# A change to a kernel

A Trainium2 kernel in raw Bass. Each change is traced through the code before it is run; then its result is given, and at the end why.

## The inputs

The reference program's inputs, by name, type and shape:

~~~text
x: float32 [8, 128, 256]
ctx_1024: float32 [8, 128, 128]
fside_BxSx2_0: float32 [8, 128, 2]
g_xattn: float32 [2]
g_ffn: float32 [2]
L0_xattn_Wq: float32 [256, 2048]
L0_xattn_Wk: float32 [128, 2048]
L0_xattn_Wv: float32 [128, 2048]
L0_xattn_Wo: float32 [2048, 256]
L0_xattn_gq: float32 [128]
L0_xattn_gk: float32 [128]
L0_ffn_W_up: float32 [1024, 256]
L0_ffn_W_gate: float32 [1024, 256]
L0_ffn_W_down: float32 [256, 1024]
L1_xattn_Wq: float32 [256, 256]
L1_xattn_Wkv: float32 [128, 512]
L1_xattn_Wout: float32 [256, 256]
L1_xattn_bout: float32 [256]
L1_ffn_gate_w: float32 [8, 256]
L1_ffn_w_gate: float32 [8, 256, 176]
L1_ffn_w_up: float32 [8, 256, 176]
L1_ffn_w_down: float32 [8, 176, 256]
~~~

## The kernel

This version passes the check below. Parts that the changes do not touch are left out, as marked.

~~~python
import math
from contextlib import ExitStack
import concourse.bass as bass
from concourse import mybir
F32 = mybir.dt.float32
F32R = mybir.dt.float32r
F16 = mybir.dt.float16
U32 = mybir.dt.uint32
ALU = mybir.AluOpType
ACT = mybir.ActivationFunctionType
AX = mybir.AxisListType
P = 128
GROUPS = 4
HG = 4
BANK = 512
def is_batch(b, batches):
    return not isinstance(b, int) or 0 <= b < batches
def is_step(i, n):
    return isinstance(i, int) and i == n
def wait_ge(engine, semaphore, value):
    if not isinstance(value, int) or value > 0:
        engine.wait_ge(semaphore, value)
def back(b, g, n):
    return (b, g - n) if g >= n else (b - 1, g - n + GROUPS)
def build(nc, io):
    B, S, D = io["x"].shape
    C = io["ctxT"].shape[0]
    INNER = io["Wq0"].shape[1]
    KT = D // P
    E0 = io["WuT"].shape[1]
    ET = E0 // P
    assert S == P and C == P and INNER == GROUPS * BANK and E0 == 2 * BANK and KT == 2
    SLOTS = B * GROUPS
    EX, _, CH = io["e_gate"].shape
# ... lines 35 to 39 left out
    with ExitStack() as ctx:
# ... lines 41 to 44 left out
        bank = [ctx.enter_context(nc.psum_tensor(f"bank{n}", [P, BANK], F32)) for n in range(8)]
        q_bank, k_bank, v_bank, tq_bank, tk_bank, s_bank, o_bank, y_bank = bank
        X = sb("X", [P, B, D])
        W1h = sb("W1h", [P, GROUPS, 4, BANK], F32R)
        W1l = sb("W1l", [P, GROUPS, 4, BANK], F32R)
        Woh = sb("Woh", [P, INNER // P, D], F32R)
        Wol = sb("Wol", [P, INNER // P, D], F32R)
        T = sb("T", [P, 3, 4 * BANK], F32R)
# ... lines 53 to 63 left out
        half_up = sb("half_up", [P, 1])
# ... lines 65 to 71 left out
        xn = sb("xn", [P, 2, D])
        xaT = sb("xaT", [P, 2, D], F32R)
        cT = sb("cT", [P, 2, P], F32R)
# ... lines 75 to 78 left out
        QT = sb("QT", [P, 2, BANK])
        KTr = sb("KTr", [P, 2, BANK])
        V = sb("V", [P, GROUPS, BANK])
# ... lines 82 to 85 left out
        PT = sb("PT", [P, BANK])
        OTh = sb("OTh", [P, 2, BANK], F32R)
        OTl = sb("OTl", [P, 2, BANK], F32R)
        xfT = sb("xfT", [P, 2, D], F32R)
        H = sb("H", [P, 2, BANK])
        HTh = sb("HTh", [P, 2, BANK], F32R)
        HTl = sb("HTl", [P, 2, BANK], F32R)
# ... lines 93 to 113 left out
        stage_hi, stage_lo = sem("stage_hi"), sem("stage_lo")
        consts, gains_done, gates_done = sem("consts"), sem("gains_done"), sem("gates_done")
        wsum_done, wtot_done, wscale_done = sem("wsum_done"), sem("wtot_done"), sem("wscale_done")
        low_done, sign_done = sem("low_done"), sem("sign_done")
        stats_done, aggr_done, eps_done, rstd_done, xn_done = (sem(n) for n in (
            "stats_done", "aggr_done", "eps_done", "rstd_done", "xn_done"))
        fstats_done, faggr_done, feps_done, frstd_done, fxn_done = (sem(n) for n in (
            "fstats_done", "faggr_done", "feps_done", "frstd_done", "fxn_done"))
        xt_done, xt_hi, xt_lo, c_hi, c_lo = (sem(n) for n in ("xt_done", "xt_hi", "xt_lo", "c_hi", "c_lo"))
        q_proj, k_proj, v_proj, sq_done, ss_done, ms_done, rs_done = (sem(n) for n in (
            "q_proj", "k_proj", "v_proj", "sq_done", "ss_done", "ms_done", "rs_done"))
        q_scaled, k_scaled, v_saved, tq_done, tk_done, qt_saved, kt_saved = (sem(n) for n in (
            "q_scaled", "k_scaled", "v_saved", "tq_done", "tk_done", "qt_saved", "kt_saved"))
        s_done, mx_done, sub_done, exp_done, sum_done, rinv_done, norm_done = (sem(n) for n in (
            "s_done", "mx_done", "sub_done", "exp_done", "sum_done", "rinv_done", "norm_done"))
        pt_done, pt_saved, o_done, o_hi, o_lo, w_done, res_done = (sem(n) for n in (
            "pt_done", "pt_saved", "o_done", "o_hi", "o_lo", "w_done", "res_done"))
        ft_done, ft_hi, ft_lo, up_done, gate_done, tanh_done, act_done, hid_done = (sem(n) for n in (
            "ft_done", "ft_hi", "ft_lo", "up_done", "gate_done", "tanh_done", "act_done", "hid_done"))
        ht_done, ht_hi, ht_lo, down_done, fres_done = (sem(n) for n in (
# ... lines 134 to 201 left out
        WO, TERN = GROUPS, GROUPS + 2
# ... lines 203 to 217 left out
        def _(e):
# ... lines 219 to 221 left out
            def load1(n, s, done):
                if n == 0:
                    for name, w in (("q", "Wq1"), ("kv", "Wkv1"), ("out", "Wout1"), ("route", "gwT")):
                        src = io[w].rearrange("(t p) n -> p t n", p=P)
                        size = src.shape[1] * src.shape[2]
                        e.dma_start(s[:, place[name]:place[name] + size].rearrange("p (t n) -> p t n", n=src.shape[2]),
                                    src).then_inc(done, 16)
                elif n <= EX // 2:
                    for m, w in enumerate(("e_gate", "e_up")):
                        for kt in range(KT):
                            a = (2 * m + kt) * 2 * CH
                            src = io[w][2 * n - 2:2 * n, kt * P:(kt + 1) * P, :].rearrange("e p f -> p e f")
                            e.dma_start(s[:, a:a + 2 * CH].rearrange("p (e f) -> p e f", f=CH), src).then_inc(done, 16)
                else:
                    a, z = ((0, 6), (6, F2 // P))[n - 1 - EX // 2]
                    src = io["e_down"].rearrange("e f d -> (e f) d").rearrange("(t p) d -> p t d", p=P)
                    e.dma_start(s[:, 0:(z - a) * D].rearrange("p (t d) -> p t d", d=D), src[:, a:z, :])\
                     .then_inc(done, 64)
            def load(c):
                s = stage[:, c % 2, :]
                if c >= 2:
                    if c - 2 < TERN:
                        e.wait_ge(stage_lo, c - 1)
                    elif c - 2 < CHUNKS:
                        e.wait_ge(sign_done, c - 2 - TERN + 1)
                    else:
                        e.wait_ge(stage_lo, TERN + c - 2 - CHUNKS + 1)
                if c < WO:
                    cols = slice(c * BANK, (c + 1) * BANK)
                    for kt in range(KT):
                        e.dma_start(s[:, kt * BANK:(kt + 1) * BANK],
                                    io["Wq0"][kt * P:(kt + 1) * P, cols]).then_inc(stage_in[c % 2], 16)
                    e.dma_start(s[:, 2 * BANK:3 * BANK], io["Wk0"][:, cols]).then_inc(stage_in[c % 2], 16)
                    e.dma_start(s[:, 3 * BANK:4 * BANK], io["Wv0"][:, cols]).then_inc(stage_in[c % 2], 16)
# ... lines 256 to 287 left out
        def _(e):
# ... lines 289 to 296 left out
            def ln_rstd(b, n, aggr, eps, done, used):
# ... lines 298 to 301 left out
                e.tensor_tensor(rstd[:, n:n + 1], var[:, n:n + 1], neg_half[:, 0:1], ALU.pow).then_inc(done, 1)
            ln_rstd(0, 0, aggr_done, eps_done, rstd_done, xn_done)
            def slot(i, g):
                if g == 2 and is_batch(i - 1, B):
                    ln_rstd(i - 1, 1, faggr_done, feps_done, frstd_done, fxn_done)
                if is_batch(i, B):
                    t = GROUPS * i + g
                    e.wait_ge(ss_done, 2 * t + 2)
                    wait_ge(e, q_scaled, t)
                    wait_ge(e, k_scaled, t)
                    e.tensor_scalar(rs[:, :], ss[:, :], 1.0 / P, 1e-5, ALU.mult, ALU.add).then_inc(ms_done, 1)
                    e.wait_ge(ms_done, t + 1)
                    e.tensor_tensor(rs[:, :], rs[:, :], neg_half[:, :], ALU.pow).then_inc(rs_done, 1)
                b, h = back(i, g, 1)
                if is_batch(b, B):
                    t = GROUPS * b + h
                    e.wait_ge(rinv_done, t + 1)
                    e.tensor_tensor(Pr[:, :, :], Pr[:, :, :],
                                    rinv[:, :].unsqueeze(2).to_broadcast([P, HG, P]), ALU.mult)\
# ... lines 321 to 324 left out
            def ln_rstd2(b, n, aggr, eps, done, used):
# ... lines 326 to 329 left out
                e.tensor_tensor(rstd[:, n:n + 1], var[:, n:n + 1], neg_half[:, 0:1], ALU.pow).then_inc(done, 1)
# ... lines 331 to 337 left out
            def weigh(b, c):
# ... lines 339 to 342 left out
                e.tensor_tensor(v, v, w_te[:, 2 * c:2 * c + 2].unsqueeze(2).to_broadcast([P, 2, CH]), ALU.mult)\
# ... lines 344 to 346 left out
            e.wait_ge(fres_done, B)
# ... lines 348 to 370 left out
                        add_bias(i + 1)
                if g == 3 and is_batch(i - 1, B):
                    weigh(i - 1, 2)
            batches(e, slot2)
        @block.scalar
        def _(e):
            def split_chunk_hi(c):
                chunk_ready(e, c)
                dst = W1h[:, c, :, :] if c < WO else \
                    Woh[:, (c - WO) * 8:(c - WO + 1) * 8, :]
                e.activation(dst, stage[:, c % 2, :].rearrange("p (t n) -> p t n", n=dst.shape[2]), ACT.Copy)\
                 .then_inc(stage_hi, 1)
            def prep(b):
# ... lines 384 to 390 stand in the diff
            split_chunk_hi(0)
            prep(0)
            def slot(i, g):
                t = GROUPS * i + g
                if is_batch(i, B):
                    e.wait_ge(q_proj, t + 1)
                    wait_ge(e, tq_done, t)
                    e.activation(Qs[:, :, :], q_bank[:, :].rearrange("p (h d) -> p h d", h=HG), ACT.Square)\
                     .then_inc(sq_done, 1)
                    e.wait_ge(k_proj, t + 1)
                    wait_ge(e, tk_done, t)
                    e.activation(Ks[:, :, :], k_bank[:, :].rearrange("p (h d) -> p h d", h=HG), ACT.Square)\
                     .then_inc(sq_done, 1)
                    e.wait_ge(v_proj, t + 1)
                    wait_ge(e, o_done, t - 3)
                    e.activation(V[:, g, :], v_bank[:, :], ACT.Copy).then_inc(v_saved, 1)
                if is_step(i, 0):
                    for c in SPLITS[g]:
                        split_chunk_hi(c)
                b, h = back(i, g, 2)
                if is_batch(b, B):
                    u = GROUPS * b + h
                    e.wait_ge(o_done, u + 1)
                    wait_ge(e, w_done, u - 1)
                    e.activation(OTh[:, h % 2, :], o_bank[:, :], ACT.Copy).then_inc(o_hi, 1)
                b, h = back(i, g, 1)
                if is_batch(b, B):
                    u = GROUPS * b + h
# ... lines 419 to 429 stand in the diff
                        if half == 0 and is_step(b, 0):
# ... lines 431 to 444 stand in the diff
                    e.activation(QT[:, g % 2, :], tq_bank[:, :], ACT.Copy).then_inc(qt_saved, 1)
                    e.wait_ge(tk_done, t + 1)
                    if is_step(i, 0) and g == 0:
# ... lines 448 to 455 stand in the diff
                hi, lo, src = layer1_chunk(n)
                e.activation(hi, src, ACT.Copy).then_inc(stage_hi, 1)
            def c_inputs(b):
                e.activation(cT[:, 0, :], ctxT[:, b, :], ACT.Copy).then_inc(c_chi, 1)
                e.wait_ge(c_turned, b + 1)
                e.activation(xaT[:, 0, :], m1[:, 0:D], ACT.Copy).then_inc(c_xhi, 1)
            def c_save(b):
                e.wait_ge(qkv_done, b + 1)
                e.activation(qk[:, 0:D], m1[:, D:2 * D], ACT.Copy)
                e.activation(qk[:, D:2 * D], m2[:, 0:D], ACT.Copy).then_inc(qk_saved, 1)
                wait_ge(e, va_done, b)
                e.activation(Vn, m2[:, D:2 * D], ACT.Copy).then_inc(vn_saved, 1)
            def c_stack(b):
# ... lines 469 to 472 left out
                e.activation(SQ[:, :, 0:2, :], r3[:, 0].unsqueeze(2).to_broadcast(two), ACT.Copy).then_inc(stack_hi, 1)
                e.activation(SK[:, :, 0:3:2, :], r3[:, 1].unsqueeze(2).to_broadcast(two), ACT.Copy)\
                 .then_inc(stack_hi, 1)
            def exp_group(b, j):
                e.wait_ge(st_done, SG * b + j + 1)
                wait_ge(e, av_done, SG * b + j - 3)
                e.activation(E2[:, j % 4, :], s_banks[j % 2][:, :], ACT.Exp, scale=float(D1) ** -0.5)\
                 .then_inc(e_done, 1)
            def ot2_save(b):
                e.wait_ge(ot2_done, b + 1)
                e.activation(OT2[0], m1[:, 0:D], ACT.Copy).then_inc(ot2_hi, 1)
            def d_inputs(b):
                e.wait_ge(d_turned, b + 1)
                wait_ge(e, u2_done, 4 * b)
                e.activation(xfT[:, 0, :], m1[:, 0:D], ACT.Copy).then_inc(d_xhi, 1)
# ... lines 488 to 490 left out
            def tanh_chunk(b, c):
# ... lines 492 to 497 left out
                e.activation(H2[:, c * 2 * CH:(c + 1) * 2 * CH], g_bank[:, 0:2 * CH], ACT.Tanh, scale=0.5)\
                 .then_inc(g_tanh, 1)
            def ht_hi2(b, c):
# ... lines 501 to 503 left out
                e.activation(HT2[0][:, a * P:z * P], m3[:, 0:(z - a) * P], ACT.Copy).then_inc(h2t_hi, 1)
            e.wait_ge(ang_done, 1)
            e.activation(trig[:, :, :, :, :], ang[:, :, :, :, :], ACT.Sin).then_inc(trig_done, 1)
            e.wait_ge(fres_done, B)
# ... lines 508 to 512 left out
            def slot2(i, g):
# ... lines 514 to 519 left out
                if g == 1:
                    if is_batch(i, B):
                        e.wait_ge(t1_saved, 2 * i + 2)
                        wait_ge(e, st_done, SG * i)
                        e.activation(KT2.rearrange("p t q -> p (t q)"), KT1.rearrange("p t q -> p (t q)"), ACT.Copy)\
# ... lines 525 to 564 left out
        def _(e):
            def split_chunk_lo(c):
                e.wait_ge(stage_hi, c + 1)
                dst, hi = (W1l[:, c, :, :], W1h[:, c, :, :]) if c < WO else \
                    (Wol[:, (c - WO) * 8:(c - WO + 1) * 8, :], Woh[:, (c - WO) * 8:(c - WO + 1) * 8, :])
                e.tensor_tensor(dst, stage[:, c % 2, :].rearrange("p (t n) -> p t n", n=dst.shape[2]),
                                hi.bitcast(F32), ALU.subtract).then_inc(stage_lo, 1)
            def signs(n):
                c = TERN + n
                w, t = stage[:, c % 2, :], T[:, n, :]
# ... lines 575 to 578 left out
                e.tensor_scalar(wscale[:, n:n + 1], y_sum[:, n:n + 1], 1.0 / (4 * BANK * P), 1e-8,
                                ALU.mult, ALU.add).then_inc(low_done, 1)
                e.wait_ge(low_done, 4 * n + 1)
                e.tensor_scalar(th[:, n:n + 1], wscale[:, n:n + 1], 0.5, None, ALU.mult).then_inc(low_done, 1)
                e.tensor_scalar(nth[:, n:n + 1], wscale[:, n:n + 1], -0.5, None, ALU.mult).then_inc(low_done, 1)
                e.wait_ge(low_done, 4 * n + 3)
                e.tensor_scalar(t, w, nth[:, n:n + 1], None, ALU.is_lt).then_inc(low_done, 1)
                e.wait_ge(low_done, 4 * n + 4)
                e.scalar_tensor_tensor(out=t, in0=w, scalar=th[:, n:n + 1], in1=t.bitcast(F32),
                                       op0=ALU.is_gt, op1=ALU.subtract).then_inc(sign_done, 1)
            y_sum = v_bank[:, D:D + 3]
            def ln_stats(b, n, stats_sem, aggr_sem, src):
                wait_ge(e, (rstd_done, frstd_done)[n], b)
                e.bn_stats(stats[:, n, :], src).then_inc(stats_sem, 1)
                e.wait_ge(stats_sem, b + 1)
                e.bn_aggr(mv[:, n, :], stats[:, n, :]).then_inc(aggr_sem, 1)
            def ln_apply(b, n, rstd_sem, done, src, turned):
                e.wait_ge(rstd_sem, b + 1)
                wait_ge(e, turned, b)
                e.tensor_scalar(xn[:, n, :], src, mv[:, n, 0:1], rstd[:, n:n + 1], ALU.subtract, ALU.mult)\
                 .then_inc(done, 1)
            def prep(b):
                e.wait_ge(c_hi, b + 1)
# ... lines 602 to 608 stand in the diff
            e.wait_ge(small_in, 64)
            e.tensor_tensor(gqk[:, :], gains[:, 0:1], gains[:, 1:2], ALU.mult).then_inc(gains_done, 1)
            ln_apply(0, 0, rstd_done, xn_done, X[:, 0, :], xt_done)
            split_chunk_lo(0)
            prep(0)
            def slot(i, g):
                t = GROUPS * i + g
                if g == 2 and is_batch(i - 1, B):
                    b = i - 1
                    e.wait_ge(w_done, GROUPS * b + GROUPS)
                    e.scalar_tensor_tensor(out=X[:, b, :], in0=y_bank[:, 0:D], scalar=tgates[:, 0:1],
                                           in1=X[:, b, :], op0=ALU.mult, op1=ALU.add).then_inc(res_done, 1)
                    e.wait_ge(res_done, b + 1)
# ... lines 622 to 628 left out
                if is_step(i, 0):
                    for c in SPLITS[g]:
                        split_chunk_lo(c)
                if g == 2 and is_batch(i - 1, B):
                    b = i - 1
                    ln_apply(b, 1, frstd_done, fxn_done, X[:, b, :], ft_done)
                b, h = back(i, g, 1)
                if is_batch(b, B):
                    u = GROUPS * b + h
                    sc = s_bank[:, :].rearrange("p (h k) -> p h k", h=HG)
                    e.wait_ge(s_done, u + 1)
# ... lines 640 to 642 left out
                    e.tensor_tensor(Pr[:, :, :], sc, mx[:, :].unsqueeze(2).to_broadcast([P, HG, P]),
                                    ALU.subtract).then_inc(sub_done, 1)
                if is_batch(i, B):
                    e.wait_ge(rs_done, t + 1)
                    e.tensor_tensor(Qs[:, :, :], q_bank[:, :].rearrange("p (h d) -> p h d", h=HG),
                                    rs[:, 0:HG].unsqueeze(2).to_broadcast([P, HG, P]), ALU.mult)\
                     .then_inc(q_scaled, 1)
                    e.tensor_tensor(Ks[:, :, :], k_bank[:, :].rearrange("p (h d) -> p h d", h=HG),
                                    rs[:, HG:2 * HG].unsqueeze(2).to_broadcast([P, HG, P]), ALU.mult)\
                     .then_inc(k_scaled, 1)
                b, h = back(i, g, 2)
                if is_batch(b, B):
                    e.wait_ge(o_hi, GROUPS * b + h + 1)
                    e.tensor_tensor(OTl[:, h % 2, :], o_bank[:, :], OTh[:, h % 2, :].bitcast(F32),
                                    ALU.subtract).then_inc(o_lo, 1)
                b, h = back(i, g, 1)
                if is_batch(b, B):
                    u = GROUPS * b + h
# ... lines 661 to 665 left out
                if g == 2 and is_batch(i, B) and is_batch(i + 1, B):
                    if is_step(i, 0):
                        e.wait_ge(x_in[1], 16)
                    ln_stats(i + 1, 0, stats_done, aggr_done, X[:, i + 1, :])
                if g == 3 and is_batch(i, B) and is_batch(i + 1, B):
                    ln_apply(i + 1, 0, rstd_done, xn_done, X[:, i + 1, :], xt_done)
                if is_step(i, 1) and g < 2:
                    signs(g)
                if is_step(i, 1) and g == 2:
                    signs(2)
                    e.tensor_scalar(half_up[:, :], wscale[:, 0:1], 0.5, None, ALU.mult).then_inc(wscale_done, 1)
                    e.tensor_tensor(ffn_scale[:, 0:1], wscale[:, 1:2], wscale[:, 2:3], ALU.mult)\
                     .then_inc(wscale_done, 1)
                    e.wait_ge(wscale_done, 2)
# ... lines 680 to 706 stand in the diff
                    if is_step(b, 0):
                        e.wait_ge(wscale_done, 3)
                    e.scalar_tensor_tensor(out=X[:, b, :], in0=v_bank[:, 0:D], scalar=ffn_scale[:, 0:1],
                                           in1=X[:, b, :], op0=ALU.mult, op1=ALU.add).then_inc(fres_done, 1)
                if g == 3 and is_batch(i, B) and is_batch(i + 1, B):
                    prep(i + 1)
                b, h = back(i, g, 1)
                if is_batch(b, B):
# ... lines 715 to 720 stand in the diff
                hi, lo, src = layer1_chunk(n)
                e.tensor_tensor(lo, src, hi.bitcast(F32), ALU.subtract).then_inc(stage_lo, 1)
            def lnc_stats(b):
                wait_ge(e, c_rstd, b)
                e.bn_stats(stats[:, 0, :], X[:, b, :]).then_inc(c_stats, 1)
                e.wait_ge(c_stats, b + 1)
                e.bn_aggr(mv[:, 0, :], stats[:, 0, :]).then_inc(c_aggr, 1)
            def c_inputs(b):
                e.wait_ge(c_rstd, b + 1)
                wait_ge(e, c_turned, b)
                e.tensor_scalar(xn[:, 0, :], X[:, b, :], mv[:, 0, 0:1], rstd[:, 0:1], ALU.subtract, ALU.mult)\
                 .then_inc(c_xn, 1)
                e.wait_ge(c_chi, b + 1)
                e.tensor_tensor(cT[:, 1, :], ctxT[:, b, :], cT[:, 0, :].bitcast(F32), ALU.subtract)\
                 .then_inc(c_clo, 1)
                e.wait_ge(c_xhi, b + 1)
                e.tensor_tensor(xaT[:, 1, :], m1[:, 0:D], xaT[:, 0, :].bitcast(F32), ALU.subtract)\
                 .then_inc(c_xlo, 1)
            def rope(b):
# ... lines 740 to 744 left out
                e.tensor_tensor(r[:, :, :, 0], x[:, :, :, 1],
                                s_[:, :, 0].unsqueeze(1).to_broadcast(four), ALU.mult).then_inc(rope_a, 1)
                e.tensor_tensor(r[:, :, :, 1], x[:, :, :, 0],
                                s_[:, :, 1].unsqueeze(1).to_broadcast(four), ALU.mult).then_inc(rope_a, 1)
                e.wait_ge(rope_a, 2 * b + 2)
                q3 = qk.rearrange("p (h d) -> p h d", d=D1)
                e.tensor_tensor(q3, q3, cos8[:, b, :].unsqueeze(1).to_broadcast([P, 2 * H1, D1]), ALU.mult)\
# ... lines 752 to 756 left out
                e.tensor_tensor(SQ[:, :, 2, :], r3[:, 0], SQ[:, :, 0, :], ALU.subtract).then_inc(stack_lo, 1)
                e.tensor_tensor(SK[:, :, 1, :], r3[:, 1], SK[:, :, 0, :], ALU.subtract).then_inc(stack_lo, 1)
# ... lines 759 to 771 left out
            def split_max(b):
                e.wait_ge(smax_done, SG * b + SG)
                e.tensor_scalar(SQ[:, :, 3, 0], Mx[:, :], 1.0 / 64, None, ALU.mult).then_inc(m_split, 1)
                e.wait_ge(m_split, 4 * b + 1)
                e.scalar_tensor_tensor(out=Mr[:, :], in0=Mx[:, :], scalar=1.0 / 64, in1=SQ[:, :, 3, 0],
                                       op0=ALU.mult, op1=ALU.subtract).then_inc(m_split, 1)
# ... lines 778 to 780 left out
                e.tensor_tensor(SQ[:, :, 3, 2], Mr[:, :], SQ[:, :, 3, 1], ALU.subtract).then_inc(m_split, 1)
# ... lines 782 to 785 left out
            def attn_norm(b):
# ... lines 787 to 791 left out
                e.tensor_tensor(On.rearrange("p (h c) -> p h c", h=H1), ov[:, :, 0:D1],
                                rz[:, :].unsqueeze(2).to_broadcast([P, H1, D1]), ALU.mult).then_inc(on_done, 1)
            def attn_out(b):
                e.wait_ge(ot2_hi, b + 1)
                e.tensor_tensor(OT2[1], m1[:, 0:D], OT2[0].bitcast(F32), ALU.subtract).then_inc(ot2_lo, 1)
                e.wait_ge(w2_done, b + 1)
                e.wait_ge(bias_added, b + 1)
                e.scalar_tensor_tensor(out=X[:, b, :], in0=m1[:, D:2 * D], scalar=tgates[:, 1:2],
                                       in1=X[:, b, :], op0=ALU.mult, op1=ALU.add).then_inc(cres_done, 1)
# ... lines 801 to 814 left out
            def route(b):
                n = 12 * b
                def step(k, ins):
                    ins.then_inc(route_step, 1)
# ... lines 819 to 834 left out
            def hidden(b, c):
                cols = slice(c * 2 * CH, (c + 1) * 2 * CH)
                n = 4 * b + c
                e.wait_ge(g_tanh, n + 1)
                e.scalar_tensor_tensor(out=H2[:, cols], in0=H2[:, cols], scalar=1.0, in1=g_bank[:, 0:2 * CH],
                                       op0=ALU.add, op1=ALU.mult).then_inc(g_act, 1)
                e.wait_ge(g_act, n + 1)
                e.wait_ge(u2_done, n + 1)
                e.tensor_tensor(H2[:, cols], H2[:, cols], u_bank[:, 0:2 * CH], ALU.mult).then_inc(h2_done, 1)
            def ht_lo2(b, c):
                a, z = CHUNK_TILES[c]
                e.wait_ge(h2t_hi, 4 * b + c + 1)
                e.tensor_tensor(HT2[1][:, a * P:z * P], m3[:, 0:(z - a) * P], HT2[0][:, a * P:z * P].bitcast(F32),
                                ALU.subtract).then_inc(h2t_lo, 1)
            def d_out(b):
                e.wait_ge(dn_done, b + 1)
                e.scalar_tensor_tensor(out=X[:, b, :], in0=m3[:, 0:D], scalar=tgates[:, 3:4],
                                       in1=X[:, b, :], op0=ALU.mult, op1=ALU.add).then_inc(dres_done, 1)
            def angles():
                n = [0]
                def step(ins):
                    n[0] += 1
                    ins.then_inc(ang_step, 1)
# ... lines 858 to 867 left out
                step(e.scalar_tensor_tensor(out=ang_flat, in0=turns[:, :], scalar=-(2 * math.pi - 6.28125),
                                            in1=ang_flat, op0=ALU.mult, op1=ALU.add))
# ... lines 870 to 877 left out
                step(e.tensor_scalar(s8[:, :, :, 0], s3, -1.0, None, ALU.mult))
            angles()
            e.wait_ge(fres_done, B)
# ... lines 881 to 931 left out
                    if is_batch(i, B) and is_batch(i + 1, B):
                        t1_save(i + 1)
            batches(e, slot2)
        @block.tensor
        def _(e):
            def three(out, lh, ll, rh, rl, start, stop):
                e.matmul(out, lh, rh, start=start, stop=False)
                e.matmul(out, lh, rl, start=False, stop=False)
                return e.matmul(out, ll, rh, start=False, stop=stop)
            def turn(out_bank, src, n, done):
                for k in range(n):
                    ins = e.transpose(out_bank[:, k * P:(k + 1) * P], src(k), ident[:, :])
# ... lines 944 to 1078 stand in the diff
                    wait_ge(e, pt_saved, u)
                    turn(tq_bank, lambda k: Pr[:, k, :], HG, pt_done)
            batches(e, slot)
            def c_turn(b):
                e.wait_ge(c_xn, b + 1)
                if b is not None:
                    wait_ge(e, route_step, 12 * (b - 2) + 1)
                turn(m1, lambda k: xn[:, 0, k * P:(k + 1) * P], KT, c_turned)
            def c_project(b):
                e.wait_ge(c_xlo, b + 1)
                e.wait_ge(c_clo, b + 1)
                wait_ge(e, t2_saved, b)
                for kt in range(KT):
                    wh, wl = w2("q", kt, D)
                    three(m1[:, D:2 * D], xaT[:, 0, kt * P:(kt + 1) * P], xaT[:, 1, kt * P:(kt + 1) * P],
                          wh, wl, kt == 0, kt == KT - 1)
                wh, wl = w2("kv", 0, 2 * D)
                three(m2[:, :], cT[:, 0, :], cT[:, 1, :], wh, wl, True, True).then_inc(qkv_done, 1)
            def t1(b):
# ... lines 1098 to 1100 left out
                for stack, out in ((SQ, m1), (SK, m2)):
                    flat = stack.rearrange("p h s d -> p (h s d)")
                    for k in range(SG):
                        ins = e.transpose(out[:, :].bitcast(F16)[:, k * P:(k + 1) * P],
                                          flat[:, k * P:(k + 1) * P], ident16[:, :])
                ins.then_inc(t1_done, 1)
            def t2(b):
                e.wait_ge(m_split, 4 * b + 4)
                flat = SQ.rearrange("p h s d -> p (h s d)")
                for k in range(SG):
                    ins = e.transpose(m2[:, :].bitcast(F16)[:, k * P:(k + 1) * P],
                                      flat[:, k * P:(k + 1) * P], ident16[:, :])
                ins.then_inc(t2_done, 1)
            def score_group(b, j):
# ... lines 1115 to 1119 left out
                rows = slice(32 * (j % HG), 32 * (j % HG) + 24)
                for k in range(HG):
                    tile = HG * (j // HG) + k
                    ins = e.matmul(s_banks[j % 2][:, k * P:(k + 1) * P], QT1[rows, tile, :], KT1[rows, tile, :],
                                   start=True, stop=True)
                ins.then_inc(sc_done, 1)
            def shifted_group(b, j):
# ... lines 1127 to 1131 left out
                rows = slice(32 * (j % HG), 32 * (j % HG) + 32)
                for k in range(HG):
                    tile = HG * (j // HG) + k
                    ins = e.matmul(s_banks[j % 2][:, k * P:(k + 1) * P], KT2[rows, tile, :], QT2[rows, tile, :],
                                   start=True, stop=True)
                ins.then_inc(st_done, 1)
            def av_group(b, j):
# ... lines 1139 to 1142 left out
                for k, h in enumerate(heads(j)):
                    ins = e.matmul(ov_bank[:, 9 * h:9 * h + 9], E2[:, j % 4, k * P:(k + 1) * P], Va[:, h, :],
                                   start=True, stop=True)
                ins.then_inc(av_done, 1)
            def attn_out(b):
                e.wait_ge(on_done, b + 1)
                turn(m1, lambda k: On[:, k * P:(k + 1) * P], KT, ot2_done)
                e.wait_ge(ot2_lo, b + 1)
                for kt in range(KT):
                    wh, wl = w2("out", kt, D)
                    ins = three(m1[:, D:2 * D], OT2[0][:, kt * P:(kt + 1) * P], OT2[1][:, kt * P:(kt + 1) * P],
                                wh, wl, kt == 0, kt == KT - 1)
                ins.then_inc(w2_done, 1)
# ... lines 1156 to 1158 left out
            def logits(b):
                e.wait_ge(d_xlo, b + 1)
                for kt in range(KT):
                    wh, wl = w2("route", kt, EX)
                    ins = three(m1[:, D:D + EX], xfT[:, 0, kt * P:(kt + 1) * P], xfT[:, 1, kt * P:(kt + 1) * P],
                                wh, wl, kt == 0, kt == KT - 1)
                ins.then_inc(route_done, 1)
            def expert_chunk(b, c):
                wait_ge(e, h2_done, 4 * b + c)
                for m, (out, done) in enumerate(((g_bank, g2_done), (u_bank, u2_done))):
                    for kt in range(KT):
                        wh, wl = w2("exp", 4 * c + 2 * m + kt, 2 * CH)
                        ins = three(out[:, 0:2 * CH], xfT[:, 0, kt * P:(kt + 1) * P], xfT[:, 1, kt * P:(kt + 1) * P],
                                    wh, wl, kt == 0, kt == KT - 1)
                    ins.then_inc(done, 1)
# ... lines 1174 to 1180 left out
            def down(b):
                e.wait_ge(h2t_lo, 4 * b + 4)
                for k in range(F2 // P):
                    cols = slice(k * P, (k + 1) * P)
                    ins = three(m3[:, 0:D], HT2[0][:, cols], HT2[1][:, cols], woh[:, k * D:(k + 1) * D],
                                wol[:, k * D:(k + 1) * D], k == 0, k == F2 // P - 1)
                ins.then_inc(dn_done, 1)
            e.wait_ge(fres_done, B)
            e.wait_ge(consts, 5 + EX + 4)
            e.wait_ge(stage_lo, TERN + L1_CHUNKS)
# ... lines 1191 to 1263 left out
def kernel(**inputs):
# ... lines 1265 to 1269 left out
    for name, source in INS.items():
# ... lines 1271 to 1273 left out
        io[name] = nc.dram_tensor(f"in_{name}", a.shape, mybir.dt.from_np(a.dtype), kind="ExternalInput").ap()
    shape = np.asarray(inputs["x"]).shape
    io["out"] = nc.dram_tensor("out_x", shape, F32, kind="ExternalOutput").ap()
    build(nc, io)
    return run_bass_kernel_spmd(nc, [arrays], core_ids=[0]).results[0]["out_x"]
~~~

## The check

Each version is built for the chip and then run in the instruction-level simulator with its race detector on. The run must end, and the outputs must be finite and agree with the reference within bounds. A version can fail by a data race, a semaphore race, a deadlock, NaN or inf, wrong values, a read of memory that it has not written, or a refusal by the build. The simulator fills memory that was never written with NaN and refuses most reads of bytes that still belong to an earlier tile. The race detector takes semaphore waits and drains, with what follows from them, as order. Queue order serves between TensorE's matmuls and transposes, except in the row-tile case below; on another engine it does not order a compute instruction's write after an earlier compute instruction's read, whatever the distance. It also counts as data races, when nothing orders them, two engines on one PSUM bank and 32-partition quadrant, reads included; two matmuls from different row tiles of one tiling mode into one bank and quadrant; and two Pool instructions in which different Q7 cores both read or both write the same 16 partitions, the cores being counted from each operand's start partition. A wait on an engine's compute instruction covers its earlier compute instructions. Most reads of SBUF or PSUM bytes last written under another tensor's name are refused, padding included.

## Change 1, to the kernel above

~~~diff
--- before.py
+++ after.py
@@ -384,7 +384,7 @@
                 wait_ge(e, v_proj, GROUPS * b)
                 e.activation(cT[:, 0, :], ctxT[:, b, :], ACT.Copy).then_inc(c_hi, 1)
                 e.wait_ge(xt_done, b + 1)
-                e.activation(xaT[:, 0, :], v_bank[:, 0:D], ACT.Copy).then_inc(xt_hi, 1)
+                e.activation(xaT[:, 0, :], tk_bank[:, 0:D], ACT.Copy).then_inc(xt_hi, 1)
             e.wait_ge(small_in, 64)
             e.activation(tgates[:, :], gates[:, :], ACT.Tanh).then_inc(gates_done, 1)
             e.wait_ge(ctx_in, 16)
@@ -419,11 +419,6 @@
                     e.wait_ge(sub_done, u + 1)
                     e.activation(Pr[:, :, :], Pr[:, :, :], ACT.Exp, scale=float(P) ** -0.5)\
                      .then_inc(exp_done, 1)
-                if g == 2 and is_batch(i - 1, B):
-                    b = i - 1
-                    e.wait_ge(ft_done, b + 1)
-                    wait_ge(e, gate_done, 2 * b)
-                    e.activation(xfT[:, 0, :], tk_bank[:, 0:D], ACT.Copy).then_inc(ft_hi, 1)
                 for half, (fg, lag) in enumerate(((3, 1), (0, 2))):
                     b = i - lag
                     if g == fg and is_batch(b, B):
@@ -431,14 +426,8 @@
                             e.wait_ge(wscale_done, 1)
                         e.wait_ge(up_done, 2 * b + half + 1)
                         wait_ge(e, ht_done, 2 * b + half - 1)
-                        e.activation(H[:, half, :], k_bank[:, :], ACT.Tanh, scale=half_up[:, 0:1])\
+                        e.activation(H[:, half, :], v_bank[:, :], ACT.Tanh, scale=half_up[:, 0:1])\
                          .then_inc(tanh_done, 1)
-                for half, fg in enumerate((0, 1)):
-                    b = i - 2
-                    if g == fg and is_batch(b, B):
-                        e.wait_ge(ht_done, 2 * b + half + 1)
-                        wait_ge(e, down_done, b)
-                        e.activation(HTh[:, half, :], tk_bank[:, :], ACT.Copy).then_inc(ht_hi, 1)
                 if is_batch(i, B):
                     e.wait_ge(tq_done, t + 1)
                     wait_ge(e, s_done, t - 1)
@@ -448,8 +437,18 @@
                         e.wait_ge(gains_done, 1)
                     e.activation(KTr[:, g % 2, :], tk_bank[:, :], ACT.Copy, scale=gqk[:, 0:1])\
                      .then_inc(kt_saved, 1)
-                    if g == 3 and is_batch(i + 1, B):
-                        prep(i + 1)
+                if g < 2 and is_batch(i - 2, B):
+                    b = i - 2
+                    e.wait_ge(ht_done, 2 * b + g + 1)
+                    wait_ge(e, down_done, b)
+                    e.activation(HTh[:, g, :], tk_bank[:, :], ACT.Copy).then_inc(ht_hi, 1)
+                if g == 2 and is_batch(i - 1, B):
+                    b = i - 1
+                    e.wait_ge(ft_done, b + 1)
+                    wait_ge(e, gate_done, 2 * b)
+                    e.activation(xfT[:, 0, :], tk_bank[:, 0:D], ACT.Copy).then_inc(ft_hi, 1)
+                if g == 3 and is_batch(i, B) and is_batch(i + 1, B):
+                    prep(i + 1)
             batches(e, slot)
             def split_hi(n):
                 chunk_ready(e, CHUNKS + n)
@@ -602,7 +601,7 @@
                 e.tensor_tensor(cT[:, 1, :], ctxT[:, b, :], cT[:, 0, :].bitcast(F32), ALU.subtract)\
                  .then_inc(c_lo, 1)
                 e.wait_ge(xt_hi, b + 1)
-                e.tensor_tensor(xaT[:, 1, :], v_bank[:, 0:D], xaT[:, 0, :].bitcast(F32), ALU.subtract)\
+                e.tensor_tensor(xaT[:, 1, :], tk_bank[:, 0:D], xaT[:, 0, :].bitcast(F32), ALU.subtract)\
                  .then_inc(xt_lo, 1)
             e.wait_ge(x_in[0], 16)
             ln_stats(0, 0, stats_done, aggr_done, X[:, 0, :])
@@ -680,27 +679,16 @@
                     e.scalar_tensor_tensor(out=ffn_scale[:, 0:1], in0=ffn_scale[:, 0:1], scalar=half_up[:, 0:1],
                                            in1=tgates[:, 2:3], op0=ALU.mult, op1=ALU.mult)\
                      .then_inc(wscale_done, 1)
-                if g == 2 and is_batch(i - 1, B):
-                    b = i - 1
-                    e.wait_ge(ft_hi, b + 1)
-                    e.tensor_tensor(xfT[:, 1, :], tk_bank[:, 0:D], xfT[:, 0, :].bitcast(F32), ALU.subtract)\
-                     .then_inc(ft_lo, 1)
                 for half, (fg, lag) in enumerate(((3, 1), (0, 2))):
                     b = i - lag
                     if g == fg and is_batch(b, B):
                         n = 2 * b + half
                         e.wait_ge(tanh_done, n + 1)
-                        e.scalar_tensor_tensor(out=H[:, half, :], in0=H[:, half, :], scalar=1.0, in1=k_bank[:, :],
+                        e.scalar_tensor_tensor(out=H[:, half, :], in0=H[:, half, :], scalar=1.0, in1=v_bank[:, :],
                                                op0=ALU.add, op1=ALU.mult).then_inc(act_done, 1)
                         e.wait_ge(act_done, n + 1)
                         e.wait_ge(gate_done, n + 1)
-                        e.tensor_tensor(H[:, half, :], H[:, half, :], q_bank[:, :], ALU.mult).then_inc(hid_done, 1)
-                for half, fg in enumerate((0, 1)):
-                    b = i - 2
-                    if g == fg and is_batch(b, B):
-                        e.wait_ge(ht_hi, 2 * b + half + 1)
-                        e.tensor_tensor(HTl[:, half, :], tk_bank[:, :], HTh[:, half, :].bitcast(F32),
-                                        ALU.subtract).then_inc(ht_lo, 1)
+                        e.tensor_tensor(H[:, half, :], H[:, half, :], s_bank[:, :], ALU.mult).then_inc(hid_done, 1)
                 if g == 2 and is_batch(i - 2, B):
                     b = i - 2
                     e.wait_ge(down_done, b + 1)
@@ -715,6 +703,16 @@
                     e.wait_ge(pt_done, GROUPS * b + h + 1)
                     wait_ge(e, o_done, GROUPS * b + h)
                     e.tensor_copy(PT[:, :], tq_bank[:, :]).then_inc(pt_saved, 1)
+                if g < 2 and is_batch(i - 2, B):
+                    b = i - 2
+                    e.wait_ge(ht_hi, 2 * b + g + 1)
+                    e.tensor_tensor(HTl[:, g, :], tk_bank[:, :], HTh[:, g, :].bitcast(F32),
+                                    ALU.subtract).then_inc(ht_lo, 1)
+                if g == 2 and is_batch(i - 1, B):
+                    b = i - 1
+                    e.wait_ge(ft_hi, b + 1)
+                    e.tensor_tensor(xfT[:, 1, :], tk_bank[:, 0:D], xfT[:, 0, :].bitcast(F32), ALU.subtract)\
+                     .then_inc(ft_lo, 1)
             batches(e, slot)
             def split_lo(n):
                 e.wait_ge(stage_hi, TERN + n + 1)
@@ -944,135 +942,150 @@
                 ins.then_inc(done, 1)
             def prep(b):
                 e.wait_ge(xn_done, b + 1)
-                wait_ge(e, v_saved, GROUPS * b)
-                turn(v_bank, lambda k: xn[:, 0, k * P:(k + 1) * P], KT, xt_done)
+                wait_ge(e, kt_saved, GROUPS * b)
+                turn(tk_bank, lambda k: xn[:, 0, k * P:(k + 1) * P], KT, xt_done)
             e.wait_ge(consts, 4)
             prep(0)
+            def project(i, g):
+                t = GROUPS * i + g
+                if g == 0:
+                    e.wait_ge(xt_lo, i + 1)
+                    e.wait_ge(c_lo, i + 1)
+                if is_step(i, 0):
+                    e.wait_ge(stage_lo, g + 1)
+                wait_ge(e, q_scaled, t)
+                for kt in range(KT):
+                    ins = three(q_bank[:, :], xaT[:, 0, kt * P:(kt + 1) * P], xaT[:, 1, kt * P:(kt + 1) * P],
+                                W1h[:, g, kt, :], W1l[:, g, kt, :], kt == 0, kt == KT - 1)
+                ins.then_inc(q_proj, 1)
+                wait_ge(e, k_scaled, t)
+                three(k_bank[:, :], cT[:, 0, :], cT[:, 1, :], W1h[:, g, 2, :], W1l[:, g, 2, :], True, True)\
+                    .then_inc(k_proj, 1)
+                wait_ge(e, v_saved, t)
+                if g == 0:
+                    wait_ge(e, act_done, 2 * (i - 2) + 1)
+                if g == 1:
+                    wait_ge(e, act_done, 2 * (i - 2) + 2)
+                if g == 3:
+                    wait_ge(e, fres_done, i - 1)
+                if is_step(i, 1) and g > 0:
+                    e.wait_ge(low_done, 4 * (g - 1) + 1)
+                three(v_bank[:, :], cT[:, 0, :], cT[:, 1, :], W1h[:, g, 3, :], W1l[:, g, 3, :], True, True)\
+                    .then_inc(v_proj, 1)
+            def scores(b, h, g):
+                u = GROUPS * b + h
+                e.wait_ge(qt_saved, u + 1)
+                e.wait_ge(kt_saved, u + 1)
+                wait_ge(e, sub_done, u)
+                if g == 0:
+                    wait_ge(e, hid_done, 2 * (b - 1) + 1)
+                if g == 1:
+                    wait_ge(e, hid_done, 2 * (b - 2) + 2)
+                for k in range(HG):
+                    cols = slice(k * P, (k + 1) * P)
+                    ins = e.matmul(s_bank[:, cols], QT[:, h % 2, cols], KTr[:, h % 2, cols],
+                                   start=True, stop=True)
+                ins.then_inc(s_done, 1)
+            def values(b, h):
+                u = GROUPS * b + h
+                e.wait_ge(pt_saved, u + 1)
+                wait_ge(e, o_lo, u)
+                for k in range(HG):
+                    cols = slice(k * P, (k + 1) * P)
+                    ins = e.matmul(o_bank[:, cols], V[:, h, cols], PT[:, cols], start=True, stop=True)
+                ins.then_inc(o_done, 1)
+            def out_project(b, h):
+                u = GROUPS * b + h
+                e.wait_ge(o_lo, u + 1)
+                if h == 0:
+                    wait_ge(e, res_done, b)
+                if is_step(b, 0):
+                    e.wait_ge(stage_lo, WO + h // 2 + 1)
+                for k in range(HG):
+                    cols = slice(k * P, (k + 1) * P)
+                    ins = three(y_bank[:, 0:D], OTh[:, h % 2, cols], OTl[:, h % 2, cols],
+                                Woh[:, h * HG + k, :], Wol[:, h * HG + k, :],
+                                h == 0 and k == 0, h == GROUPS - 1 and k == HG - 1)
+                ins.then_inc(w_done, 1)
+            def up_gate(b, half, t):
+                n = 2 * b + half
+                e.wait_ge(ft_lo, b + 1)
+                if is_step(b, 0):
+                    e.wait_ge(sign_done, 2)
+                e.wait_ge(v_saved, t + 1)
+                wait_ge(e, act_done, n)
+                e.wait_ge(sub_done, t)
+                wait_ge(e, hid_done, n)
+                for out, m, done in ((v_bank, 0, up_done), (s_bank, 1, gate_done)):
+                    for kt in range(KT):
+                        w = T[:, m, kt * E0 + half * BANK:kt * E0 + (half + 1) * BANK]
+                        for part in range(2):
+                            ins = e.matmul(out[:, :], xfT[:, part, kt * P:(kt + 1) * P], w,
+                                           start=(kt == 0 and part == 0), stop=(kt == KT - 1 and part == 1))
+                    ins.then_inc(done, 1)
+            def ffn_down(b, t):
+                e.wait_ge(ht_lo, 2 * b + 2)
+                if is_step(b, 0):
+                    e.wait_ge(sign_done, 3)
+                e.wait_ge(v_saved, t + 1)
+                for k in range(ET):
+                    cols = slice((k % HG) * P, (k % HG + 1) * P)
+                    for part, HT in enumerate((HTh, HTl)):
+                        ins = e.matmul(v_bank[:, 0:D], HT[:, k // HG, cols], T[:, 2, k * D:(k + 1) * D],
+                                       start=(k == 0 and part == 0), stop=(k == ET - 1 and part == 1))
+                ins.then_inc(down_done, 1)
             def slot(i, g):
                 t = GROUPS * i + g
-                if is_batch(i, B):
-                    if g == 0:
-                        e.wait_ge(xt_lo, i + 1)
-                        e.wait_ge(c_lo, i + 1)
-                    if is_step(i, 0):
-                        e.wait_ge(stage_lo, g + 1)
-                    wait_ge(e, q_scaled, t)
-                    if g == 0:
-                        wait_ge(e, hid_done, 2 * (i - 2) + 1)
-                    if g == 1:
-                        wait_ge(e, hid_done, 2 * (i - 2) + 2)
-                    for kt in range(KT):
-                        ins = three(q_bank[:, :], xaT[:, 0, kt * P:(kt + 1) * P], xaT[:, 1, kt * P:(kt + 1) * P],
-                                    W1h[:, g, kt, :], W1l[:, g, kt, :], kt == 0, kt == KT - 1)
-                    ins.then_inc(q_proj, 1)
-                    wait_ge(e, k_scaled, t)
-                    three(k_bank[:, :], cT[:, 0, :], cT[:, 1, :], W1h[:, g, 2, :], W1l[:, g, 2, :], True, True)\
-                        .then_inc(k_proj, 1)
-                    wait_ge(e, v_saved, t)
-                    if g == 3:
-                        wait_ge(e, fres_done, i - 1)
-                    if is_step(i, 1) and g > 0:
-                        e.wait_ge(low_done, 4 * (g - 1) + 1)
-                    three(v_bank[:, :], cT[:, 0, :], cT[:, 1, :], W1h[:, g, 3, :], W1l[:, g, 3, :], True, True)\
-                        .then_inc(v_proj, 1)
-                b, h = back(i, g, 1)
-                if is_batch(b, B):
-                    u = GROUPS * b + h
-                    e.wait_ge(qt_saved, u + 1)
-                    e.wait_ge(kt_saved, u + 1)
-                    wait_ge(e, sub_done, u)
-                    for k in range(HG):
-                        cols = slice(k * P, (k + 1) * P)
-                        ins = e.matmul(s_bank[:, cols], QT[:, h % 2, cols], KTr[:, h % 2, cols],
-                                       start=True, stop=True)
-                    ins.then_inc(s_done, 1)
-                b, h = back(i, g, 2)
-                if is_batch(b, B):
-                    u = GROUPS * b + h
-                    e.wait_ge(pt_saved, u + 1)
-                    wait_ge(e, o_lo, u)
-                    for k in range(HG):
-                        cols = slice(k * P, (k + 1) * P)
-                        ins = e.matmul(o_bank[:, cols], V[:, h, cols], PT[:, cols], start=True, stop=True)
-                    ins.then_inc(o_done, 1)
+                t_v = t if is_batch(i, B) else SLOTS - 1
+                b1, h1 = back(i, g, 1)
+                b2, h2 = back(i, g, 2)
+                if g != 0 and is_batch(i, B):
+                    project(i, g)
+                if is_batch(b1, B):
+                    scores(b1, h1, g)
+                if is_batch(b2, B):
+                    values(b2, h2)
+                if g == 0 and is_batch(i, B):
+                    project(i, g)
                 if is_step(i, 1) and g < 3:
                     e.wait_ge(wsum_done, g + 1)
                     e.wait_ge(v_saved, t + 1)
                     e.matmul(v_bank[:, D + g:D + g + 1], ones[:, :], wsum[:, g:g + 1], start=True, stop=True)\
                      .then_inc(wtot_done, 1)
-                if g == 2 and is_batch(i - 1, B):
-                    b = i - 1
-                    e.wait_ge(fxn_done, b + 1)
-                    e.wait_ge(kt_saved, t if is_batch(i, B) else SLOTS)
-                    turn(tk_bank, lambda k: xn[:, 1, k * P:(k + 1) * P], KT, ft_done)
-                for half, (fg, lag) in enumerate(((3, 1), (0, 2))):
-                    b = i - lag
-                    if g == fg and is_batch(b, B):
-                        if half == 0:
-                            e.wait_ge(ft_lo, b + 1)
-                        if is_step(b, 0):
-                            e.wait_ge(sign_done, 2)
-                        e.wait_ge(k_scaled, t + 1 if is_batch(i, B) else SLOTS)
-                        e.wait_ge(q_scaled, t + 1 if is_batch(i, B) else SLOTS)
-                        if half == 1:
-                            e.wait_ge(hid_done, 2 * b + 1)
-                        for bank_, m, done in ((k_bank, 0, up_done), (q_bank, 1, gate_done)):
-                            for kt in range(KT):
-                                w = T[:, m, kt * E0 + half * BANK:kt * E0 + (half + 1) * BANK]
-                                for part in range(2):
-                                    ins = e.matmul(bank_[:, :], xfT[:, part, kt * P:(kt + 1) * P], w,
-                                                   start=(kt == 0 and part == 0), stop=(kt == KT - 1 and part == 1))
-                            ins.then_inc(done, 1)
-                for half, fg in enumerate((0, 1)):
-                    b = i - 2
-                    if g == fg and is_batch(b, B):
-                        n = 2 * b + half
-                        e.wait_ge(hid_done, n + 1)
-                        wait_ge(e, ht_lo, n)
-                        e.wait_ge(kt_saved, t if is_batch(i, B) else SLOTS)
-                        turn(tk_bank, lambda k: H[:, half, k * P:(k + 1) * P], HG, ht_done)
+                if g == 3 and is_batch(i - 1, B):
+                    up_gate(i - 1, 0, t_v)
+                if g == 0 and is_batch(i - 2, B):
+                    up_gate(i - 2, 1, t_v)
                 if g == 2 and is_batch(i - 2, B):
-                    b = i - 2
-                    e.wait_ge(ht_lo, 2 * b + 2)
-                    if is_step(b, 0):
-                        e.wait_ge(sign_done, 3)
-                    e.wait_ge(v_saved, t + 1 if is_batch(i, B) else SLOTS)
-                    for k in range(ET):
-                        cols = slice((k % HG) * P, (k % HG + 1) * P)
-                        for part, HT in enumerate((HTh, HTl)):
-                            ins = e.matmul(v_bank[:, 0:D], HT[:, k // HG, cols], T[:, 2, k * D:(k + 1) * D],
-                                           start=(k == 0 and part == 0), stop=(k == ET - 1 and part == 1))
-                    ins.then_inc(down_done, 1)
+                    ffn_down(i - 2, t_v)
                 if is_batch(i, B):
                     e.wait_ge(q_scaled, t + 1)
                     wait_ge(e, pt_saved, t - 1)
                     turn(tq_bank, lambda k: Qs[:, k, :], HG, tq_done)
                     e.wait_ge(k_scaled, t + 1)
                     wait_ge(e, kt_saved, t)
-                    if g < 2 and is_batch(i - 2, B):
-                        e.wait_ge(ht_lo, 2 * (i - 2) + g + 1)
-                    if g == 2 and is_batch(i - 1, B):
-                        e.wait_ge(ft_lo, i)
+                    if g in (1, 2):
+                        wait_ge(e, ht_lo, 2 * (i - 2) + g)
+                    if g == 3:
+                        wait_ge(e, ft_lo, i)
                     turn(tk_bank, lambda k: Ks[:, k, :], HG, tk_done)
-                b, h = back(i, g, 2)
-                if is_batch(b, B):
-                    u = GROUPS * b + h
-                    e.wait_ge(o_lo, u + 1)
-                    if h == 0:
-                        wait_ge(e, res_done, b)
-                    if is_step(b, 0):
-                        e.wait_ge(stage_lo, WO + h // 2 + 1)
-                    for k in range(HG):
-                        cols = slice(k * P, (k + 1) * P)
-                        ins = three(y_bank[:, 0:D], OTh[:, h % 2, cols], OTl[:, h % 2, cols],
-                                    Woh[:, h * HG + k, :], Wol[:, h * HG + k, :],
-                                    h == 0 and k == 0, h == GROUPS - 1 and k == HG - 1)
-                    ins.then_inc(w_done, 1)
+                if is_batch(b2, B):
+                    out_project(b2, h2)
+                if g < 2 and is_batch(i - 2, B):
+                    n = 2 * (i - 2) + g
+                    e.wait_ge(hid_done, n + 1)
+                    wait_ge(e, ht_lo, n)
+                    e.wait_ge(kt_saved, t_v + 1)
+                    turn(tk_bank, lambda k: H[:, g, k * P:(k + 1) * P], HG, ht_done)
+                if g == 2 and is_batch(i - 1, B):
+                    e.wait_ge(fxn_done, i)
+                    e.wait_ge(kt_saved, t_v + 1)
+                    wait_ge(e, ht_lo, 2 * (i - 2) + 2)
+                    turn(tk_bank, lambda k: xn[:, 1, k * P:(k + 1) * P], KT, ft_done)
                 if g == 3 and is_batch(i, B) and is_batch(i + 1, B):
                     prep(i + 1)
-                b, h = back(i, g, 1)
-                if is_batch(b, B):
-                    u = GROUPS * b + h
+                if is_batch(b1, B):
+                    u = GROUPS * b1 + h1
                     e.wait_ge(norm_done, u + 1)
                     if is_batch(i, B):
                         e.wait_ge(qt_saved, t + 1)
~~~

### Trace

1. Diff, hunk by hunk.
 - Scalar prep: the xaT high half is read from tk_bank instead of v_bank.
 - Scalar slot: the ft_hi and ht_hi blocks move behind kt_saved. Tanh reads v_bank instead of k_bank. prep(i+1) is now a separate block after them.
 - Vector prep: the xaT low half is read from tk_bank.
 - Vector slot: act_done reads v_bank, and hid_done reads s_bank instead of q_bank. ht_lo and ft_lo move to the slot's end.
 - TensorE: prep turns into tk_bank. Slot work becomes project, scores, values, out_project, up_gate and ffn_down. A clamped index `t_v = t if is_batch(i, B) else SLOTS - 1` is added. At g == 0 project follows scores and values. up_gate writes v_bank and s_bank. The ht and ft turns move behind the Ks turn.

2. tk_bank inside one batch. For slot (i,2) the order on TensorE is Ks turn, then ft turn with `e.wait_ge(kt_saved, t_v + 1)`. The next Ks turn, at (i,3), has `if g == 3: wait_ge(e, ft_lo, i)`. prep(i+1) follows at (i,3) with kt_saved 4(i+1), which is that slot's own save. The Ks turn of (i+1,0) stands behind project(i+1,0), which waits xt_lo i+2. The ht turns at (i,0) and (i,1) are followed by Ks turns at g = 1, 2 that wait ht_lo 2(i-2)+1 and +2. Every writer of tk_bank has a wait on the previous reader, so the bank is closed in the steady state.

3. tk_bank in the tail, i = B. t_v = SLOTS-1, so kt_saved waits SLOTS, the last save there is. The ft turn at (B,2) waits ht_lo 2(B-2)+2, and the ht turn of (B+1,0) waits hid_done 2(B-1)+1, which Vector issues after ft_lo of batch B-1. This holds.

4. v_bank in the steady state. Writers: project V, wtot at i = 1, up at g = 3 and g = 0, and down at g = 2. up half 0 of b = i-2 runs at (i-1,3), and project(i,0) waits act_done 2(i-2)+1. up half 1 runs at (i,0), and project(i,1) waits act_done 2(i-2)+2. down runs at (i,2), and project(i,3) waits fres_done i-1. up_gate itself waits v_saved t+1. The bank is ordered.

5. v_bank in the tail. At (B,3) up_gate(B-1,0) overwrites columns that fres_done of batch B-2 reads, and no project is there to wait for fres_done. Is that a race? up_gate waits ft_lo B. Vector issues that ft_lo at the end of slot (B,2), behind the fres instruction of the same slot, and a wait covers earlier instructions of that engine. Closed.

6. Could the reordering deadlock? At (i,0) TensorE first runs scores, which needs qt_saved and kt_saved from the previous slot and hid_done 2(i-2)+1, a Vector instruction of slot (i-1,3). values needs pt_saved and o_lo of earlier slots. Scalar's q_proj wait comes after those. up_gate needs v_saved t+1, early in Scalar's slot, and sub_done t, early in Vector's. Tanh stands after Exp and before the qt save, and the Qs turn comes after up_gate. Vector's ft_lo stands after pt_saved; TensorE issues the ft turn before the Pr turn, so neither waits for the other. prep's order agrees likewise. No cycle appears in the printed lines.

7. s_bank in the steady state. scores at slot t writes u = t-1. Vector's sub for that u, preceded by whatever finds mx, reads s_bank in the same slot. up_gate writes the bank later in that slot, guarded by `e.wait_ge(sub_done, t)`, where t is the argument t_v. With i < B, t_v = t, so count t is sub of u = t-1, precisely the scores just written. At (2,0), for B > 2, t = 8 and scores u = 7: sub_done 8 is right. Afterwards scores at g = 0 waits hid_done for half 0 and at g = 1 for half 1.

8. s_bank at (B,0). Here t = SLOTS, and scores(B-1,3) writes u = SLOTS-1. Then up_gate(B-2,1) runs with t_v = SLOTS-1 and waits sub_done SLOTS-1, the sub of u = SLOTS-2. The sub of u = SLOTS-1, count SLOTS, is not asked for. With B = 2: scores u = 7 is issued at (2,0), and up_gate(0,1,7) waits sub_done 7 although 8 is the count that frees the bank.

9. Does another wait cover it? up_gate's others are ft_lo B-1 (Vector slot (B-1,2)), v_saved SLOTS (Scalar slot (B-1,3)), act_done and hid_done 2(B-2)+1 (Vector slot (B-1,3)). values(B-1,2), between scores and up_gate, waits pt_saved SLOTS-1 and o_lo SLOTS-2, both before Vector's slot (B,0). project is skipped because is_batch(B, B) is false. Vector's sub waits s_done SLOTS, so it can start only after scores, in slot (B,0); no listed wait reaches it. The four up matmuls into v_bank in between only delay; they order nothing.

10. Consequence. The gate matmuls write s_bank while Vector's read of the last group's scores is unordered with them, in the same bank and quadrants. The Trainium skill's PSUM page says that a TensorE write and a VectorE access to one bank and quadrant are not arbitrated and collide. Scores could also be overwritten before they are subtracted.

11. The same clamp at (B,3): up_gate(B-1,0) waits sub_done SLOTS-1, but ft_lo B covers the sub of slot (B,0). At (B+1,0), hid_done covers it too. So only (B,0) is exposed. It needs B of at least 2, which the code's use of `x_in[1]` and of step 1 for the signs supports. The body of batches is left out; the tail slots are implied by the is_batch guards.

12. xfT: ft_hi of b = i-1 waits gate_done 2b, behind half 1 of batch i-2 at (i,0). Operands: matmuls still write PSUM, and each changed Vector instruction has one PSUM input. These are legal.

13. Weighing: no hang, unwritten read or refusal shows. The one fault is the sub_done count, one short at slot (B,0), leaving the gate matmul into s_bank unordered with the last softmax subtraction. The forecast is a data race on that PSUM bank, with wrong values only as a possible consequence.

Verdict before the run: it fails with a data race (chance of passing: 6 in 100).

### Result

The version failed with a data race.

~~~text
PsumBankConflict: PSUM bank conflict (core 0): PE WRITE(bank5) and the earlier DVE READ(bank5) both use PSUM bank 5, partitions 0-31, and nothing orders them: the earlier instruction is DVE instruction #461 and engine PE is only synchronized with DVE instructions through #460.
Prior Instruction I-1935 : DVE TensorReduce wait:S[s_done]>=32 out=[dt.float32@mx_set:[[4, 128], [1, 4]]] in=[dt.float32@bank5_set:[[512, 128], [128, 4], [1, 128]]] op=AluOpType.max axis=AxisListType.X  update:S[mx_done]++1
Current Instruction I-3848 :  PE Matmult out=[dt.float32@bank5_set:[[512, 128], [1, 512]]] in=[dt.float32r@T_set+2560:[[6144, 128], [1, 512]], dt.float32r@xfT_set:[[512, 128], [1, 128]]] start_tensor_calc=True stop_tensor_calc=False tile_size=(128, 128) tile_position=(0, 0) 
~~~

## Trying a fix

Steps 8 and 9 found it. The earlier `TensorReduce` waits `s_done` 32, so SLOTS is 32; bank5 is `s_bank`, and PE knows DVE #460, not #461. Clamped `t_v` makes `sub_done` 31; the repair must ask 32 there, keeping 31 at (B-1,3).

~~~diff
--- before.py
+++ after.py
@@ -1008,5 +1008,5 @@
                                 h == 0 and k == 0, h == GROUPS - 1 and k == HG - 1)
                 ins.then_inc(w_done, 1)
-            def up_gate(b, half, t):
+            def up_gate(b, half, t, subs):
                 n = 2 * b + half
                 e.wait_ge(ft_lo, b + 1)
@@ -1015,5 +1015,5 @@
                 e.wait_ge(v_saved, t + 1)
                 wait_ge(e, act_done, n)
-                e.wait_ge(sub_done, t)
+                e.wait_ge(sub_done, subs)
                 wait_ge(e, hid_done, n)
                 for out, m, done in ((v_bank, 0, up_done), (s_bank, 1, gate_done)):
@@ -1038,4 +1038,5 @@
                 t = GROUPS * i + g
                 t_v = t if is_batch(i, B) else SLOTS - 1
+                t_s = t if is_batch(i, B) else SLOTS
                 b1, h1 = back(i, g, 1)
                 b2, h2 = back(i, g, 2)
@@ -1054,7 +1055,7 @@
                      .then_inc(wtot_done, 1)
                 if g == 3 and is_batch(i - 1, B):
-                    up_gate(i - 1, 0, t_v)
+                    up_gate(i - 1, 0, t_v, t_s)
                 if g == 0 and is_batch(i - 2, B):
-                    up_gate(i - 2, 1, t_v)
+                    up_gate(i - 2, 1, t_v, t_s)
                 if g == 2 and is_batch(i - 2, B):
                     ffn_down(i - 2, t_v)
~~~

At (B,0) the gate matmul now waits for subtraction SLOTS, which follows the maximum on Vector, so both reads of `s_bank` are over. The scores that feed it are issued earlier on TensorE, so no cycle appears. Steady slots keep their count, and SLOTS is never exceeded. The `v_saved` and `kt_saved` counts stay right. The main risk is a hidden fault in left-out lines or in the later tail slots, which looks small. Chance of passing: 86 in 100.

The patched version passed the check.

The run confirms the count: with `subs` at SLOTS in slot (B,0) the race is gone and nothing deadlocks. It does not show how a chip behaves, since the patched version was not run on one. The patch cures the fault and keeps the change. The waits at (B,3) and (B+1,0) also ask for SLOTS now, but step 11's waits already covered that, so no overlap is given up. The printed code shows no other place to mend.

## Why change 1 failed

The rule comes from the check: a PE write and a DVE read of one PSUM bank and quadrant need a wait or drain between them. Before the change the gate wrote `q_bank` behind a `q_scaled` wait clamped to SLOTS, so this pair did not exist. A chip is exposed too: the Trainium skill's PSUM page says that the hardware neither arbitrates nor stalls.

The trace in hindsight. Step 8 decided it: it found `t_v` = SLOTS-1 giving one `sub_done` too few at (B,0), and step 9 ruled out the other waits. Its B = 2 example (7 against 8) is the same arithmetic as 31 against 32.

Steps 10 and 13 name the subtraction; the message names the max reduction before it, which step 7 left as "whatever finds mx" because those lines are left out. Both reads lack the same wait. Steps 3, 5 and 11 reason over tail slots that the left-out body of `batches` runs; the message and the passing run of the patched version fit them. The run also bears out step 6's finding of no cycle, with the longer wait in place.

To carry over. When one clamped index feeds waits on several semaphores in a pipeline's tail, compute each count at the first tail slot: `t + 1` on a producer that has stopped and `t` on one still a slot behind need different clamps.
